# A change to a kernel

A Trainium2 kernel in raw Bass. Each change is traced through the code before it is run; then its result is given, and at the end why.

## The inputs

From the reference program:

~~~python
kernel_name = 'mk_early_fusion_d2_tok_img256_r4_f450c7'
~~~

The reference program's inputs, by name, type and shape:

~~~text
x: float32 [8, 64, 128, 64]
txt: float32 [8, 32, 64]
L0_tok_W: float32 [64, 1152]
L0_attn_w_qkv: float32 [64, 192]
L0_attn_b_qkv: float32 [192]
L0_attn_w_out: float32 [64, 64]
L0_attn_b_out: float32 [64]
L0_ffn_gate_w: float32 [64, 16]
L0_ffn_gate_b: float32 [16]
L0_ffn_w1: float32 [16, 64, 128]
L0_ffn_b1: float32 [16, 128]
L0_ffn_w2: float32 [16, 128, 64]
L0_ffn_b2: float32 [16, 64]
L0_ffn_gamma: float32 [64]
L0_ffn_beta: float32 [64]
L1_attn_E: float32 [64, 256]
L1_attn_Dx: float32 [256, 64]
L1_attn_Dy: float32 [256, 64]
L1_ffn_Wg: float32 [8, 64]
L1_ffn_bg: float32 [8]
L1_ffn_W1: float32 [8, 256, 64]
L1_ffn_b1: float32 [8, 256]
L1_ffn_W2: float32 [8, 64, 256]
L1_ffn_b2: float32 [8, 64]
~~~

## The kernel

This version passes the check below. Parts that the changes do not touch are left out, as marked.

~~~python
from contextlib import ExitStack
import numpy as np
import concourse.bass as bass
from concourse import mybir
from concourse.alu_op_type import AluOpType as ALU
F32 = mybir.dt.float32
BF16 = mybir.dt.bfloat16
U32 = mybir.dt.uint32
ACT = mybir.ActivationFunctionType
AX = mybir.AxisListType
P = 128
B, C, T, V, D = 8, 64, 128, 64, 64
STRIDE, PATCH = 8, 16
WIN = T // STRIDE
TXT = 32
TOK = V * WIN
SEQ = TOK + TXT
NT = -(-SEQ // P)
FULL = SEQ // P
CH = SEQ // 3
NC = SEQ // CH
HEADS, DH = 8, 8
QUAD = 4
HG = HEADS // QUAD
# ... lines 25 to 44 left out
    at = np.arange(NT)[None, :] * P + np.arange(P)[:, None]
# ... lines 46 to 58 left out
class Program:
    def __init__(self, nc, ctx, arg, const, out):
        self.nc, self.ctx, self.arg, self.const, self.out = nc, ctx, arg, const, out
        self.hid = ctx.enter_context(nc.sbuf_tensor("hid", [P, B, NT, D], F32))
        self.eye = ctx.enter_context(nc.sbuf_tensor("eye", [P, P], F32))
# ... lines 64 to 68 left out
        self.sum_scr = nc.dram_tensor("sum_scr", (B, HG, P, SEQ), F32, kind="Internal").ap()
        self.max_scr = nc.dram_tensor("max_scr", (B * HG, PARTS, QUAD * FULL + 1, P), BF16, kind="Internal").ap()
        self.sems, self.sem_ctx = [], ExitStack()
    def sem(self, name):
        self.sems.append(self.sem_ctx.enter_context(self.nc.semaphore(name)))
        return self.sems[-1]
    def software_dma_sem(self, name):
        return self.ctx.enter_context(self.nc.semaphore(name))
    def other_sems(self):
        self.sems, self.sem_ctx, self.kept = [], ExitStack(), (self.sems, self.sem_ctx)
# ... lines 79 to 81 left out
        self.kept = now
# ... lines 83 to 87 left out
    for lo, n in SHARE:
        sp.dma_start(keys[r + lo * DH:r + (lo + n) * DH, :, :],
                     g.qk_scr[b, 1, heads, 0:n, :, :].rearrange("h a d t -> (a d) h t")).then_inc(half_in[b % 2][p], 16)
def set_ones(do, keys, ones_set):
    for p in range(HG):
        rows = keys[64 * p + 32:64 * p + 64, :, :].rearrange("p h t -> p (h t)").bitcast(U32)
        do.memset(rows, 0x3F803F80).then_inc(ones_set, 1)
def tokens_project_stage(g, v_all, first):
# ... lines 96 to 98 left out
    PIECES = 4
# ... lines 100 to 102 left out
    QH = FULL // 2
    consts_in, w_in, txt_in, bias_in = g.sem("consts_in"), g.sem("w_in"), g.software_dma_sem("txt_in"), g.sem("bias_in")
# ... lines 105 to 108 left out
    turned, stored, zeroed, eye_ready, set_up = g.sem("turned"), g.sem("stored"), g.sem("zeroed"), g.sem("eye_ready"), g.sem("set_up")
# ... lines 110 to 117 left out
    with ExitStack() as c:
        sb = lambda n, s, d=F32: c.enter_context(nc.sbuf_tensor(n, s, d))
        ps = lambda n, s: c.enter_context(nc.psum_tensor(n, s, F32))
# ... lines 121 to 127 left out
        cen, xn = sb("a_cen", [P, 2, FULL, D]), sb("a_xn", [P, 2, QH, 2, D])
# ... lines 129 to 139 left out
        block = c.enter_context(nc.Block())
# ... lines 141 to 480 left out
def layernorm_apply(nc, dve, n, src, dst, mv, sems, rows_done, twice=False):
    dve.wait_ge(sems[2], 2 * n + 2)
    for t in range(NT):
        rows = src(t) if not twice else src(t).unsqueeze(1).to_broadcast([P, 2, D])
# ... lines 485 to 496 left out
def attend_stage(g, v_all, own, steps, late_ctx, first):
    nc = g.nc
    NQ = B * HG
    QN = SEQ - TOK
# ... lines 501 to 520 left out
    w_in, biased, den_in, num_in, inverted, inv_sent, inv_in, att_ready, joined = (
# ... lines 522 to 527 left out
    def load_sums(sp, b):
# ... lines 529 to 533 left out
        rows = g.sum_scr[b, :, :, :].rearrange("p (i r) t -> r (p i) t", r=32)
# ... lines 535 to 557 left out
    def project(pe, b, out, out_text):
        r = slice(b % 2 * D, b % 2 * D + D)
        pe.wait_ge(w_in, 48)
        pe.wait_ge(att_ready, b + 1)
        for t in range(FULL):
            nc.tensor.matmul(out[:, t * D:t * D + D], attT[r, t * P:t * P + P], w_out[r, :], start=True, stop=True)
        return nc.tensor.matmul(out_text[0:TXT, 0:D], attT[r, TOK:SEQ], w_out[r, :], start=True, stop=True)
    def add_rows(dve, b, out, out_text):
        dve.wait_ge(biased, B + 1)
        nc.vector.tensor_tensor(g.hid[:, b, 0:FULL, :].rearrange("p t d -> p (t d)"), g.hid[:, b, 0:FULL, :].rearrange("p t d -> p (t d)"),
                                out, ALU.add).then_inc(joined, 1)
        nc.vector.tensor_tensor(g.hid[0:TXT, b, FULL, :], g.hid[0:TXT, b, FULL, :], out_text[0:TXT, 0:D], ALU.add).then_inc(joined, 1)
        dve.wait_ge(joined, 2 * b + 2)
    own["late"] = (load_sums, spread_inverse, invert, divide, project, add_rows)
    with ExitStack() as c:
        sb = lambda n, s, d=F32: c.enter_context(nc.sbuf_tensor(n, s, d))
        ps = lambda n, s: c.enter_context(nc.psum_tensor(n, s, F32))
# ... lines 575 to 579 left out
        def parts_sent(engine):
            for e in range(2):
                for i in range(PARTS):
                    engine.wait_ge(first["sent"][e][i], 16 * (B // 2))
# ... lines 584 to 587 left out
        bias = sb("c_bias", [P, D])
        p_m = ps("b_p_m", [P, 2, 2, 512])
# ... lines 590 to 596 stand in the diff
        TEXT_KEYS, TEXT_ROWS, TEXT_END = FULL_ROWS, FULL_ROWS + 1, FULL_ROWS + 2
# ... lines 598 to 603 left out
        def slot(j, x):
            if j < NQ:
# ... lines 606 to 760 left out
        def _(dve):
# ... lines 762 to 790 left out
            def turned(j):
# ... lines 792 to 801 left out
                else:
                    dve.sem_inc(rows_free, 1)
            nc.vector.memset(p_o[:, :], 0.0).then_inc(sums_clear, 1)
            def join(b):
                X = slot_of[b, JOIN]
                rows_there(X)
                add_rows(dve, b, p_m[:, X % 2, 0, :], p_m[:, X % 2, 1, :])
                dve.sem_inc(rows_free, 1)
            keep_weights, double, untangle, _, keep_gates, _ = scalar_steps(dve, nc.vector.tensor_copy)
            measure, gather, normalise, rank, choose, _ = vector_steps(dve)
            def gate_first_batch():
# ... lines 813 to 815 left out
                normalise(0)
                double(0)
                measure(1)
# ... lines 819 to 825 stand in the diff
                rank(0, 1)
# ... lines 827 to 829 left out
            left = [MS] * NQ
            for X, (j, x) in enumerate(SLOTS):
# ... lines 832 to 848 left out
        def _(pe):
# ... lines 850 to 880 left out
            def rows(j, x):
# ... lines 882 to 891 left out
                elif x == TEXT_KEYS:
                    for y in range(FULL_ROWS):
                        i, t = divmod(y, FULL)
                        bank, at = divmod(y * QN, 512)
# ... lines 896 to 938 left out
            def weigh(j, lo, hi):
# ... lines 940 to 951 left out
                else:
                    slot = (US * j + lo) % PR_RING
                    for t in range(4 if jt < FULL else 1):
                        for i in range(QUAD):
                            at = (t * QUAD + i) * QN if jt < FULL else 0
# ... lines 957 to 963 left out
            pending, block = [], []
            for j in range(NQ):
                b, p = divmod(j, HG)
                pe.wait_ge(max_in[p], MAX_IN * (b + 1))
                lo = 0
                for u in range(US):
# ... lines 970 to 977 left out
                    for step in alone[U]:
                        rows(*step)
# ... lines 980 to 988 stand in the diff
                    if u in LAST:
                        block.append((j, lo, u + 1))
                        lo = u + 1
                    if u in BLOCK_END:
                        for group in pending:
                            weigh(*group)
# ... lines 995 to 1000 stand in the diff
    PR = E // 2
    UN = PR * HALVES
    UB = NC * UN
    GB = UB // 2
    TG = B * GB
    GATES = NC * PR
    XR, HR = 4, 4
    HPC = GB // NC
    HALF_OF = [(0, 0), (0, 1), (1, 0), (1, 1)]
# ... lines 1010 to 1016 stand in the diff
    misc_full, misc_free, looked = g.sem(pre + "misc_full"), g.sem(pre + "misc_free"), g.sem(pre + "looked")
    half_added, both_added = g.sem(pre + "half_added"), g.sem(pre + "both_added")
    gated, hidden_done, relu_done, summed, half_copied, sum_copied, sent = (
# ... lines 1020 to 1034 stand in the diff
    def gate_use(b, j):
        return misc_use["gate", b, j]
    def out_use(b, r):
# ... lines 1038 to 1047 stand in the diff
        b, r = divmod(n, UB)
        a, k = divmod(r, UN)
        return b, a, k // HALVES, k % HALVES
    sb = lambda n, s, d=F32: place[n] if n in place else c.enter_context(nc.sbuf_tensor(pre + n, s, d))
    w1_raw, w1 = sb("w1_raw", [P, PR, H]), sb("w1", [P, PR, H])
# ... lines 1053 to 1069 stand in the diff
        own["xd"] = [place["xd"][:, s, :] for s in range(3)]
    else:
        own["c_wide"], own["xd"] = [[sb("c_wide00", [P, PR, CH])]], [sb("xd0", [P, NT * P])]
    LOADS = 4 + 2 + FULL
    def normal(b):
        return keep[b] if keep is not None else flat[:, :, :]
    def sync_steps(sp):
        def load():
            for q in range(2):
                sp.dma_start(w1_raw[q * D:q * D + D, :, :], w1_arg.rearrange("(r q) d h -> q d r h", q=2)[q, :, :, :]).then_inc(w_in, 16)
            sp.dma_start(less_last[:], g.const["less_last"]).then_inc(w_in, 16)
            for q in range(2):
                sp.dma_start(gw_raw[q * D:q * D + D, :], gate_w).then_inc(w_in, 16)
# ... lines 1083 to 1089 stand in the diff
                sp.dma_start(gw[q * D + D - 1:q * D + D, :], gate_b.rearrange("(a e) -> a e", a=1)).then_inc(b_in, 16)
                sp.dma_start(w1[q * D + D - 1:q * D + D, :, :], b1_arg.rearrange("(r q) h -> q r h", q=2)[q:q + 1, :, :]).then_inc(b_in, 16)
            for f in range(HALVES):
                sp.dma_start(w2[:, :, f, :], w2_arg.rearrange("e (f h) d -> f h e d", h=P)[f, :, :, :]).then_inc(b_in, 16)
            if feed:
# ... lines 1095 to 1102 stand in the diff
                sp.wait_ge(gated, GATES * (b - 1))
                sp.wait_ge(summed, UB * (b - 1))
            for a in chunks:
                cols = slice(a * CH, a * CH + CH)
                for q in range(2):
                    sp.dma_start(own["c_wide"][b % 2][a][q * D:q * D + D, :, :],
                                 c_scr[b, :, cols].rearrange("(r q) t -> q r t", q=2)[q:q + 1, :, :].to_broadcast([D, PR, CH])).then_inc(c_in[b % 2][a], 16)
        def send_out(b):
            sp.wait_ge(misc_free, out_use(b, 1) + 1)
            sp.dma_start(g.out[b, 0:TOK, :].rearrange("(t p) d -> p t d", p=P), acc[b][:, 0:FULL, :]).then_inc(sent, 16)
            sp.dma_start(g.out[b, TOK:SEQ, :], acc[b][0:TXT, FULL, :]).then_inc(sent, 16)
        def main():
            for it in range(B):
                if send and it >= 1:
                    send_out(it - 1)
                if it + 1 < B:
                    spread_out(it + 1)
                    spread_in(it + 1, range(NC))
# ... lines 1121 to 1124 left out
    def pool_steps(pool):
        def clear_biases():
# ... lines 1127 to 1133 stand in the diff
            pool.wait_ge(rstd, 2 * b + 1)
            nc.gpsimd.tensor_tensor(rs[:, 0, :], rs[:, 1, :], g.minus_half[:, :], ALU.pow).then_inc(rstd, 1)
        def main(stale, answers):
            nc.gpsimd.memset(own["yT"][:, SEQ:NT * P], 0.0).then_inc(set_up, 1)
# ... lines 1138 to 1144 left out
            for it in range(B):
                if feed and it == 1:
                    pool.wait_ge(misc_free, join_use() + 1)
# ... lines 1148 to 1158 left out
    def tensor_steps(pe):
        def turn(b, j):
# ... lines 1161 to 1194 stand in the diff
                b, a, pr, f = tile_of(n)
                if n >= 2:
                    pe.wait_ge(relu_done, n - 1)
                pe.wait_ge(gated, n // HALVES + 1)
                for h, q in HALF_OF:
                    r, cols = slice(q * D, q * D + D), f * P + h * D
                    last = nc.tensor.matmul(own["p_z"][h * D:h * D + D, n % 2, q, 0:CH], w1[r, pr, cols:cols + D], own["xg"][r, n // HALVES % XR, :],
                                            start=True, stop=True, skip_group_check=True)
                last.then_inc(hidden_done, 1)
        def second(i):
            for n in (2 * i, 2 * i + 1):
                b, a, pr, f = tile_of(n)
                k = n % UN
                if k == 0:
# ... lines 1209 to 1214 stand in the diff
                                            start=(k == 0), stop=(k == UN - 1), skip_group_check=True)
                last.then_inc(summed, 1)
        def fold_weights():
            pe.wait_ge(w_in, 16 * LOADS)
# ... lines 1219 to 1221 left out
            nc.tensor.matmul(own["fold"][2][:, 0:E], less_last[:, :], gw_raw[:, :], start=True, stop=True).then_inc(folded, 1)
        def keep_warm(n):
            for _ in range(n):
                nc.tensor.matmul(own["p_z"][:, 0, 0, 0:CH], w1[0:D, 0, 0:P], own["xg"][0:D, 0, :], start=True, stop=True)
# ... lines 1226 to 1234 stand in the diff
                    for j, k in enumerate(TURNS):
                        for b in gating(i, k):
                            turn(b, j)
                    for b in gating(i, LOGITS):
                        logits(b)
                    for b in gating(i, KEEP):
                        turn_gates(b)
                    if gi in (4, 5) and it >= 1:
# ... lines 1243 to 1250 stand in the diff
            second(TG - 1)
            keep_warm(2)
# ... lines 1253 to 1256 left out
                keep_warm(5)
        return fold_weights, turn, logits, turn_gates, main
# ... lines 1259 to 1285 stand in the diff
            act.wait_ge(hidden_done, n + 1)
            if n >= HR:
                act.wait_ge(summed, n - HR + 1)
            nc.scalar.activation(own["hidden"][:, n % HR, :, :], own["p_z"][:, n % 2, :, 0:CH], ACT.Relu).then_inc(relu_done, 1)
        def copy_sum(k):
            b, a = divmod(k, NC)
            if a == 0 and b >= 1:
                act.wait_ge(misc_full, out_use(b - 1, 1) + 1)
            act.wait_ge(summed, UN * (k + 1))
            nc.scalar.copy(own["yT"][:, a * CH:a * CH + CH], own["p_y"][:, 0, 0:CH]).then_inc(half_copied, 1)
        def keep_weights():
            act.wait_ge(folded, 1)
            for k in range(2):
                copy(w1[:, :, :].rearrange("p r h -> p (r h)")[:, k * 512:k * 512 + 512], own["fold"][k][:, 0:512]).then_inc(w_copied, 1)
            copy(gw[:, :], own["fold"][2][:, 0:E]).then_inc(w_copied, 1)
# ... lines 1301 to 1319 left out
    def vector_steps(dve):
# ... lines 1321 to 1330 left out
        def normalise(b):
# ... lines 1332 to 1335 left out
            if keep is None and b >= 1:
                dve.wait_ge(doubled, b)
# ... lines 1338 to 1347 stand in the diff
                    nc.vector.max(top[:, t, :], logit[:, t, :]).then_inc(best, 1)
                dve.wait_ge(best, 2 * NT * b + NT)
                nc.vector.tensor_tensor(gap[:, :], top[:, :, 1], top[:, :, 0], ALU.subtract).then_inc(gap_ready, 1)
            if part == 1:
                for t in range(NT):
                    nc.vector.max_index(top_at[:, t, :], top[:, t, :], logit[:, t, :]).then_inc(best, 1)
        def choose(b, part):
            if part == 0:
                dve.wait_ge(w_in, 16 * LOADS)
                dve.wait_ge(best, 2 * NT * b + 2 * NT)
                nc.vector.tensor_copy(at[:, :, :], top_at[:, :, 0:2]).then_inc(step, 1)
                dve.wait_ge(gap_exp, b + 1)
                nc.vector.tensor_scalar(den[:, :], gap_e[:, :], 1.0, None, ALU.add).then_inc(step, 1)
# ... lines 1361 to 1364 left out
                nc.vector.tensor_tensor(is2[:, :, :], number[:, 0:E].unsqueeze(1).to_broadcast([P, NT, E]), wide(at[:, :, 1], E),
# ... lines 1366 to 1368 left out
                nc.vector.tensor_tensor(is1[:, :, :], is1[:, :, :], wide(wt1[:, :], E), ALU.mult).then_inc(step, 1)
            if part == 1:
                dve.wait_ge(step, 9 * b + 7)
# ... lines 1372 to 1401 stand in the diff
            dve.wait_ge(half_copied, k + 1)
            nc.vector.tensor_tensor(own["yT"][:, cols], own["yT"][:, cols], own["p_y"][:, 1, 0:CH], ALU.add).then_inc(sum_copied, 1)
# ... lines 1404 to 1410 stand in the diff
                b, r = divmod(j, GATES)
                a, pr = divmod(r, PR)
# ... lines 1413 to 1415 left out
                nc.vector.tensor_tensor(own["xg"][:, j % XR, :], own["xd"][b % 3][:, a * CH:a * CH + CH], own["c_wide"][b % 2][a][:, pr, :], ALU.mult)\
                    .then_inc(gated, 1)
        def main(answers):
            scale(0)
            for it in range(B):
                for gi in range(GB):
# ... lines 1422 to 1437 left out
                    if feed and i == INVERT_GROUP:
                        invert = own["late"][2]
# ... lines 1440 to 1447 stand in the diff
                    for b in gating(i, -4):
# ... lines 1449 to 1453 left out
                    if feed and it >= 1 and gi == 8:
                        dve.wait_ge(misc_free, out_use(it - 1, 1) + 1)
# ... lines 1456 to 1465 left out
            add_half(NC * B - 1)
            for r in range(2):
                add_out(B - 1, r)
            dve.wait_ge(misc_free, out_use(B - 1, 1) + 1)
        return measure, gather, normalise, rank, choose, main
    def main(chunks, stale, answers=None):
        with ExitStack() as c2:
            sb = lambda n, s: c2.enter_context(nc.sbuf_tensor(pre + n, s, F32))
# ... lines 1474 to 1480 stand in the diff
                own["xd"] = own["xd"] + [sb("xd1", [P, NT * P]), own["spare"][:, PR * CH:PR * CH + NT * P]]
            block = c2.enter_context(nc.Block())
            @block.sync
# ... lines 1484 to 1512 left out
EARLY, LATE_ROW = 2, 32
# ... lines 1514 to 1516 left out
    sb = lambda n, s: c.enter_context(g.nc.sbuf_tensor("f_" + n, s, F32))
# ... lines 1518 to 1520 left out
            "w_in": g.sem("f_w_in"), "step": [g.sem(f"f_step{k}") for k in range(3)],
# ... lines 1522 to 1529 left out
def feed_measure(g, dve, feed, k, b):
    nc, rows = g.nc, g.hid[:, b, :, :] if k == 1 else feed["sums"][b]
# ... lines 1532 to 1544 left out
    nc, mv, step = g.nc, feed["mv"][:, k, :, :], feed["step"][k]
# ... lines 1546 to 1551 left out
    nc, mv, step = g.nc, feed["mv"][:, k, :, :], feed["step"][k]
# ... lines 1553 to 1557 left out
    nc, step, n, x = g.nc, feed["step"][0], FEED_STEPS[0] * b, feed["sums"][b]
# ... lines 1559 to 1574 left out
    nc, step, n, mv = g.nc, feed["step"][2], FEED_STEPS[2] * b, feed["mv"][:, 2, :, :]
# ... lines 1576 to 1582 left out
    sb = lambda n, s: c.enter_context(g.nc.sbuf_tensor("k_" + n, s, F32))
# ... lines 1584 to 1603 left out
def level_of(g, dve, rows, level, bufs, sem, part):
    nc = g.nc
    copied, step, n0 = sem
    scaled, small, total, kept = (bufs[n] for n in ("scaled", "small", "total", "kept"))
# ... lines 1608 to 1641 left out
def drive_block(g, u_all, feed, rate_scr, k, p_sum, own, steps):
# ... lines 1643 to 1646 left out
    joined, summed = g.sem("h_joined"), g.sem("h_summed")
    y_in, y_turned, y_ready = g.sem("h_y_in"), g.sem("h_y_turned"), g.sem("h_y_ready")
    with ExitStack() as c:
        ps = lambda n, s: c.enter_context(nc.psum_tensor("h_" + n, s, F32))
        vT = k["yT"]
        dxT = k["xr"][:, 0, :].rearrange("p (f n) -> p f n", f=2)
        both = [k["a_sb"][:, :, :, :].rearrange("p s t d -> p (s t d)"), k["laT"][:, :]]
# ... lines 1654 to 1658 left out
        block = c.enter_context(nc.Block())
        PIECES = [(0, 4), (4, 8), (8, 9)]
# ... lines 1661 to 1681 left out
        def _(pe):
            def turn(pr, i):
# ... lines 1684 to 1688 left out
                lo, hi = PIECES[i]
# ... lines 1690 to 1701 left out
            def add_up(b):
                pe.wait_ge(joined, b + 1)
                lo, hi, at = (0, EARLY, 0) if b < EARLY else (EARLY, B, 32)
# ... lines 1705 to 1743 left out
        def _(act):
            def keep(pr, i):
                lo, hi = PIECES[i]
# ... lines 1747 to 1775 left out
            keep_weights, _, _, _, _, _ = scalar_steps(act, nc.scalar.copy)
# ... lines 1777 to 1830 left out
def recall_answer_block(g, x_all, vn_all, rate_scr, feed, kb, trio, own, steps):
    nc, hid, arg = g.nc, g.hid, g.arg
    KW = 2 * NC
    scanned, set_up = kb["scanned"], g.sem("k_set_up")
# ... lines 1835 to 1840 left out
    with ExitStack() as c:
        sb = lambda n, s, d=F32: c.enter_context(nc.sbuf_tensor("k_" + n, s, d))
        ps = lambda n, s: c.enter_context(nc.psum_tensor("k_" + n, s, F32))
        tri, fade, pm, xr, state, a_sb, la, laT, yT, v_sb, dyT, eT = (
            kb[n] for n in ("tri", "fade", "pm", "xr", "state", "a_sb", "la", "laT", "yT", "v_sb", "dyT", "eT"))
        a_st, a_mv = sb("a_st", [P, NT, 6]), sb("a_mv", [P, NT, 4])
        at = slice(LATE_ROW, LATE_ROW + B - EARLY)
# ... lines 1848 to 1857 stand in the diff
        block = c.enter_context(nc.Block())
        rows_of = lambda t: P if t < FULL else TXT
        span = lambda t: slice(t * P, t * P + rows_of(t))
        wide = lambda m: m.to_broadcast([P, NT, D])
        @block.sync
# ... lines 1863 to 1902 left out
        def _(pe):
            def score(n):
# ... lines 1905 to 1909 left out
                x, rows = x_all[:, b, :, :], rows_of(t)
# ... lines 1911 to 1919 left out
            def weigh(n):
                b, t = divmod(n, NT)
                rows = rows_of(t)
# ... lines 1923 to 1972 left out
            for n in range(NT * (B + 2)):
# ... lines 1974 to 1978 left out
                if n == 0:
                    pe.wait_ge(set_up, 4)
                    pe.wait_ge(own["w_copied"], 3)
# ... lines 1982 to 1984 left out
                if 1 <= b <= B and t >= 7:
# ... lines 1986 to 1992 stand in the diff
                if b >= 2 and t >= 7 and b != B:
                    answer(b - 2, t - 7)
                if b < B:
# ... lines 1996 to 2007 stand in the diff
            def x_copy(b, t):
# ... lines 2009 to 2012 left out
                nc.scalar.copy(xr[:, m % 2, :], p_t[:, 0:2 * P]).then_inc(x_rows, 1)
            def state_copy(b, t):
                act.wait_ge(stated, FULL * b + t + 1)
                nc.scalar.mul(state[:, :, :].rearrange("p f d -> p (f d)"), p_r[:, 0:2 * D], DECAY ** -2).then_inc(held, 1)
            def laT_copy(b, k):
                act.wait_ge(la_turned, 3 * b + k + 1)
                act.wait_ge(cored, KW * b)
                nc.scalar.copy(laT[0:D, 3 * k * P:3 * k * P + 3 * P], p_y[0:D, 0:3 * P]).then_inc(laT_ready, 1)
# ... lines 2021 to 2026 left out
            def v_copy(b):
# ... lines 2028 to 2031 left out
                nc.scalar.copy(v_sb[:, b % 2, 0:FULL, :], p_v[:, :, :]).then_inc(v_kept, 1)
            _, double, untangle, soften, keep_gates, _ = scalar_steps(act, nc.scalar.copy)
            x_copy(0, 0)
            for n in range(NT * (B + 2)):
                b, t = divmod(n, NT)
                if n == 1:
                    act.wait_ge(kb["level"], LEVEL_STEPS + 1)
                    nc.scalar.mul(late["kept"].rearrange("p (a n) -> p a n", a=NC), late_level, 1.0 / DECAY).then_inc(kb["copied"], 1)
                if n == 6:
                    act.wait_ge(set_up, 4)
                if n + 1 < NT * B and t + 1 != FULL:
                    x_copy(*divmod(n + 1, NT))
                if n == AFTER:
                    act.wait_ge(weighed, NT * 5)
                    act.wait_ge(stated, FULL * 5)
# ... lines 2047 to 2063 stand in the diff
                        state_copy(b, t)
                    if t >= 7:
# ... lines 2066 to 2068 left out
        @block.vector
        def _(dve):
            def mask(n):
                rows = rows_of(n % NT)
# ... lines 2073 to 2075 left out
                nc.vector.tensor_tensor(pm[0:rows, n % 2, 0:rows], p_s[0:rows, n % 2, 0:rows], tri[0:rows, 0:rows], ALU.mult).then_inc(masked, 1)
            def gate(b, k):
                f, a = divmod(k, NC)
                cols = slice(a * CH, a * CH + CH)
# ... lines 2080 to 2110 left out
            for n in range(NT * (B + 2)):
# ... lines 2112 to 2117 left out
                if n == AFTER - 5:
                    gather(0)
                if n == AFTER - 2:
                    normalise(0)
                if n == AFTER:
                    measure(1)
                if n == AFTER + 1:
# ... lines 2125 to 2134 stand in the diff
                if n < 4:
                    level(n)
# ... lines 2137 to 2153 left out
                if b == 2 and t == 7:
                    feed_measure(g, dve, feed, 2, B - 1)
# ... lines 2156 to 2162 stand in the diff
                        a_rows(b - 1, (4, 5, 6, 7, 8))
                    if t == 1:
# ... lines 2165 to 2181 left out
def all_stages(g):
    nc, arg = g.nc, g.arg
    with ExitStack() as c:
        sb = lambda n, s: c.enter_context(nc.sbuf_tensor(n, s, F32))
# ... lines 2186 to 2193 left out
        first = {
            "half_in": [[g.sem(f"b_half_in{s}{q}") for q in range(HG)] for s in range(2)],
            "sent": [[g.sem(f"a_sent{e}{i}") for i in range(PARTS)] for e in range(2)],
            "m3": c2.enter_context(nc.sbuf_tensor("b_m3", [P, QUAD * FULL + 1, 2], F32)),
            "ones_set": [g.sem(f"b_ones_set{s}") for s in range(2)],
        }
        both = c2.enter_context(nc.sbuf_tensor("b_qk0", [P, QUAD * SEQ], F32))
# ... lines 2201 to 2203 left out
        own, first_experts, steps = moe_phase(g, c2, "d_", 16, 128, arg["L0_ffn_w1"], arg["L0_ffn_b1"], arg["L0_ffn_w2"], arg["L0_ffn_b2"],
                                              arg["L0_ffn_gate_w"], arg["L0_ffn_gate_b"], xn_all, xn_all, False, feed, {})
# ... lines 2206 to 2215 left out
        x_all = sb("m_x_all", [P, B, 2, SEQ])
        place = {
            "c_wide": x_all[:, 0:4, :, :].rearrange("p (s r) f t -> p s (r f) t", s=2),
# ... lines 2219 to 2225 stand in the diff
        with ExitStack() as c3:
            buffers = recall_buffers(g, c3, c)
            trio = c3.enter_context(nc.psum_tensor("k_trio", [P, 3, 512], F32))
            drive_block(g, x_all, feed, rate_scr, buffers, trio, own, steps)
            recall_answer_block(g, x_all, vn_all, rate_scr, feed, buffers, trio, own, steps)
# ... lines 2231 to 2260 left out
~~~

## The check

Each version is built for the chip and then run in the instruction-level simulator with its race detector on. The run must end, and the outputs must be finite and agree with the reference within bounds. A version can fail by a data race, a semaphore race, a deadlock, NaN or inf, wrong values, a read of memory that it has not written, or a refusal by the build. The simulator fills memory that was never written with NaN and refuses most reads of bytes that still belong to an earlier tile. The race detector takes semaphore waits and drains, with what follows from them, as order. Queue order serves between TensorE's matmuls and transposes, except in the row-tile case below; on another engine it does not order a compute instruction's write after an earlier compute instruction's read, whatever the distance. It also counts as data races, when nothing orders them, two engines on one PSUM bank and 32-partition quadrant, reads included; two matmuls from different row tiles of one tiling mode into one bank and quadrant; and two Pool instructions in which different Q7 cores both read or both write the same 16 partitions, the cores being counted from each operand's start partition. A wait on an engine's compute instruction covers its earlier compute instructions. Most reads of SBUF or PSUM bytes last written under another tensor's name are refused, padding included.

## Change 1, to the kernel above

~~~diff
--- before.py
+++ after.py
@@ -590,7 +590,7 @@
         p_s = ps("b_p_s", [P, S_RING, 512])
         p_o = ps("b_p_o", [P, 512])
         own["fold"] = (p_m[:, 0, 0, :], p_m[:, 0, 1, :], p_m[:, 1, 0, :])
-        own["p_g"], own["p_l"] = p_m[:, 1, 1, :], p_m[:, 1, 0, :]
+        own["p_w"] = p_m[:, 1, :, :]
         sync_steps, pool_steps, tensor_steps, scalar_steps, vector_steps = steps
         block = c.enter_context(nc.Block())
         TURN, JOIN = MS, MS + 1
@@ -819,7 +819,7 @@
                 gather(1)
                 normalise(1)
                 keep_weights()
-                for k in range(3):
+                for k in range(len(TURN_TILES)):
                     untangle(0, k)
                 double(1)
                 rank(0, 0)
@@ -980,9 +980,9 @@
                     if j == NQ - 1 and u == 4:
                         pe.wait_ge(rows_free, len(SLOTS))
                         fold_weights()
-                    if j == NQ - 1 and u in (8, 11, 14):
+                    if j == NQ - 1 and u in (8, 11):
                         turn_tokens(0, (u - 8) // 3)
-                    if j == NQ - 1 and u == 17:
+                    if j == NQ - 1 and u == 14:
                         logits(0)
                     if j == NQ - 1 and u == 40:
                         turn_gates(0)
@@ -995,6 +995,7 @@
                         pending, block = block, []
             for group in pending:
                 weigh(*group)
+TURN_TILES = [range(0, 5), range(5, NT)]
 def moe_phase(g, c, pre, E, H, w1_arg, b1_arg, w2_arg, b2_arg, gate_w, gate_b, keep, acc, send, feed, place):
     nc, hid = g.nc, g.hid
     HALVES = H // P
@@ -1010,7 +1011,6 @@
     (w_in, set_up, folded, w_copied, b_in, kept, c_sent) = (
         g.sem(pre + n) for n in ("w_in", "set_up", "folded", "w_copied", "b_in", "kept", "c_sent"))
     c_in = [[g.sem(f"{pre}c_in{s}{a}") for a in range(NC)] for s in range(2)]
-    bias_added = g.sem(pre + "bias_added")
     stats, moments, rstd, centred, normed, doubled = (
         g.sem(pre + n) for n in ("stats", "moments", "rstd", "centred", "normed", "doubled"))
     best, step, gap_ready, gap_exp = (g.sem(pre + n) for n in ("best", "step", "gap_ready", "gap_exp"))
@@ -1020,15 +1020,17 @@
         g.sem(pre + n) for n in ("gated", "hidden", "relu", "summed", "half_copied", "sum_copied", "sent"))
     c_scr = nc.dram_tensor(pre + "c_scr", (B, E, SEQ), F32, kind="Internal").ap()
     FIRST_GROUP = [0] + [max(0, (b - 1) * GB - 4) for b in range(1, B)]
-    BIAS_GROUP = [5] + [first + 10 for first in FIRST_GROUP[1:]]
     OUT_GROUP = [(b + 1) * GB + 4 for b in range(B)]
-    TURNS, LOGITS, RANK, CHOOSE, KEEP = (0, 1, 2), 3, 4, (5, 6), 7
+    TURNS, LOGITS, RANK, CHOOSE, KEEP = (0, 1), 2, 3, (4, 5), 7
+    ROWS_OF = [[(t, max(t * P, a * CH) - a * CH, min(t * P + P, a * CH + CH, SEQ) - a * CH, max(t * P, a * CH) - t * P) for t in range(NT)
+                if max(t * P, a * CH) < min(t * P + P, a * CH + CH, SEQ)] for a in range(NC)]
+    base_of = lambda t: t // 4 * D + t * E % D
     INVERT_GROUP, JOIN_GROUP = 2, 9
-    order = [(-1, j, "gate", 0, j) for j in (0, 1, 2, 3, 6)]
+    order = [(-1, j, "gate", 0, j) for j in (0, 1, 2, 3)]
     for b in range(1, B):
-        order += [(FIRST_GROUP[b] + at, 0, "gate", b, j) for j, at in enumerate(TURNS + (LOGITS,))] + [(FIRST_GROUP[b] + KEEP, 0, "gate", b, 6)]
+        order += [(FIRST_GROUP[b] + at, 0, "gate", b, j) for j, at in enumerate(TURNS + (LOGITS, KEEP))]
     for b in range(B):
-        order += [(OUT_GROUP[b] + r, 1, "out", b, r) for r in range(2)] + [(BIAS_GROUP[b], 3, "bias", b, 0)]
+        order += [(OUT_GROUP[b] + r, 1, "out", b, r) for r in range(2)]
     if feed:
         order.append((JOIN_GROUP, 1, "join", B - 1, 0))
     misc_use = {step[2:]: n for n, step in enumerate(sorted(order))}
@@ -1038,10 +1040,6 @@
         return misc_use["out", b, r]
     def join_use():
         return misc_use["join", B - 1, 0]
-    def bias_use(b):
-        return misc_use["bias", b, 0]
-    def biasing(i):
-        return [b for b in range(B) if BIAS_GROUP[b] == i]
     def gating(i, k):
         return [b for b in range(1, B) if FIRST_GROUP[b] + k == i]
     def tile_of(n):
@@ -1053,17 +1051,17 @@
     w2 = sb("w2", [P, E, HALVES, D])
     gw_raw, gw = sb("gw_raw", [P, E]), sb("gw", [P, E])
     less_last = sb("less_last", [P, P])
-    b2 = sb("b2", [FULL * E, FULL, D])
-    cT, cT_text = sb("cT", [FULL * E, P]), sb("cT_text", [E, TXT])
+    b2 = sb("b2", [P, FULL, D])
+    cT, cT_text = sb("cT", [P, 2, P]), sb("cT_text", [D, 2, TXT])
     number = sb("number", [P, EINS])
     st, mv, rs = sb("st", [P, NT, 6]), sb("mv", [P, NT, 2]), sb("rs", [P, 2, NT])
     cen = sb("cen", [P, NT, D])
     flat = sb("flat", [P, NT, D]) if keep is None else None
-    xn = sb("xn", [P, NT, 2, D])
+    xn = sb("xn", [P, NT, D])
     logit = sb("logit", [P, NT, E])
     top, top_at, at = sb("top", [P, NT, 8]), sb("top_at", [P, NT, 8], U32), sb("at", [P, NT, 2])
     gap, gap_e, wt1, wt2, den = (sb(n, [P, NT]) for n in ("gap", "gap_e", "wt1", "wt2", "den"))
-    is1, is2, cw = (sb(n, [P, NT, E]) for n in ("is1", "is2", "cw"))
+    is1, is2, cw = sb("is1", [P, NT, E]), sb("is2", [P, NT, E]), sb("cw", [P, FULL + D // E, E])
     own = {"w_copied": w_copied, "misc_free": misc_free}
     if place:
         own["c_wide"] = [[place["c_wide"][:, s, :, a * CH:a * CH + CH] for a in range(NC)] for s in range(2)]
@@ -1083,7 +1081,7 @@
             sp.dma_start(number[:, :], g.const["number"].to_broadcast([P, EINS])).then_inc(w_in, 16)
             sp.wait_ge(set_up, 1)
             for t in range(FULL):
-                sp.dma_start(b2[t * E:t * E + E, t, :], b2_arg).then_inc(w_in, 16)
+                sp.dma_start(b2[base_of(t):base_of(t) + E, t, :], b2_arg).then_inc(w_in, 16)
         def load_biases():
             sp.wait_ge(w_copied, 3)
             for q in range(2):
@@ -1095,8 +1093,8 @@
                 feed_load(g, sp, feed)
         def spread_out(b):
             sp.wait_ge(kept, 2 * b + 2)
-            sp.dma_start(c_scr[b, :, 0:TOK].rearrange("e (t p) -> t e p", p=P), cT[:, :]).then_inc(c_sent, 16)
-            sp.dma_start(c_scr[b, :, TOK:SEQ], cT_text[:, :]).then_inc(c_sent, 16)
+            sp.dma_start(c_scr[b, :, 0:TOK].rearrange("e (t p) -> t e p", p=P), cT[0:FULL * E, b % 2, :]).then_inc(c_sent, 16)
+            sp.dma_start(c_scr[b, :, TOK:SEQ], cT_text[0:E, b % 2, :]).then_inc(c_sent, 16)
             sp.wait_ge(c_sent, 32 * (b + 1))
         def spread_in(b, chunks):
             if b >= 2:
@@ -1127,7 +1125,8 @@
             nc.gpsimd.memset(b2[:, :, :], 0.0).then_inc(set_up, 1)
         def set_ones(pool):
             pool.wait_ge(set_up, 1)
-            nc.gpsimd.memset(xn[:, :, :, D - 1:D], 1.0).then_inc(set_up, 1)
+            nc.gpsimd.memset(cw[:, NT:, :], 0.0).then_inc(set_up, 1)
+            nc.gpsimd.memset(xn[:, :, D - 1:D], 1.0).then_inc(set_up, 1)
         def rstd_of(b):
             pool.wait_ge(moments, NT * (b + 1))
             nc.gpsimd.tensor_tensor(rs[:, 1, :], mv[:, :, 1], g.eps[:, :], ALU.add).then_inc(rstd, 1)
@@ -1161,34 +1160,48 @@
             pe.wait_ge(misc_free, gate_use(b, j))
             if j == 0:
                 pe.wait_ge(doubled, b + 1)
-            for t in range(4 * j, min(4 * j + 4, NT)):
-                last = nc.tensor.transpose(own["p_g"][:, t % 4 * P:t % 4 * P + P], xn[:, t, :, :].rearrange("p q d -> p (q d)"), g.eye[:])
+            for k, t in enumerate(TURN_TILES[j]):
+                for q, h in HALF_OF:
+                    r = slice(h * D, h * D + D)
+                    last = nc.tensor.matmul(own["p_w"][q * D:q * D + D, h, k * D:k * D + D], xn[r, t, :], g.eye[r, r], start=True, stop=True,
+                                            skip_group_check=True)
             last.then_inc(misc_full, 1)
         def logits(b):
-            pe.wait_ge(misc_free, gate_use(b, 3))
+            pe.wait_ge(misc_free, gate_use(b, 2))
             if b == 0:
                 pe.wait_ge(b_in, 16 * (4 + HALVES))
             for t in range(NT):
-                r, out = slice(t % 2 * D, t % 2 * D + D), (own["p_g"], own["p_l"])[t % 2]
-                last = nc.tensor.matmul(out[:, t // 2 * E:t // 2 * E + E], own["xd"][b % 3][r, t * P:t * P + P], gw[r, :], start=True, stop=True)
+                for h in range(2):
+                    k, r, at = t % 2, slice(t % 2 * D, t % 2 * D + D), t * P + h * D
+                    last = nc.tensor.matmul(own["p_w"][h * D:h * D + D, k, t // 2 * E:t // 2 * E + E], own["xd"][b % 3][r, at:at + D], gw[r, :],
+                                            start=True, stop=True, skip_group_check=True)
             last.then_inc(misc_full, 1)
         def turn_gates(b):
-            pe.wait_ge(misc_free, gate_use(b, 6))
+            pe.wait_ge(misc_free, gate_use(b, 3))
             pe.wait_ge(step, 9 * b + 9)
-            nc.tensor.transpose(own["p_g"][0:FULL * E, 0:P], cw[:, 0:FULL, :].rearrange("p t e -> p (t e)"), g.eye[:])
-            nc.tensor.transpose(own["p_g"][0:E, P:2 * P], cw[:, FULL, :], g.eye[:]).then_inc(misc_full, 1)
-        def weigh_biases(b):
-            pe.wait_ge(misc_free, bias_use(b))
-            pe.wait_ge(kept, 2 * b + 2)
-            nc.tensor.matmul(own["p_g"][:, 0:FULL * D], cT[:, :], b2[:, :, :].rearrange("r t d -> r (t d)"), start=True, stop=True)
-            nc.tensor.matmul(own["p_l"][0:TXT, 0:D], cT_text[:, :], b2[0:E, 0, :], start=True, stop=True).then_inc(misc_full, 1)
+            flat_cw = cw[:, :, :].rearrange("p t e -> p (t e)")
+            for q, h in HALF_OF:
+                r, cols = slice(h * D, h * D + D), q * D % (FULL * E)
+                nc.tensor.matmul(own["p_w"][q * D:q * D + D, h, 0:D], flat_cw[r, cols:cols + D], g.eye[r, r], start=True, stop=True, skip_group_check=True)
+            nc.tensor.matmul(own["p_w"][0:D, 0, D:D + TXT], flat_cw[0:D, FULL * E:FULL * E + D], g.eye[0:D, 0:TXT], start=True, stop=True,
+                             skip_group_check=True).then_inc(misc_full, 1)
+        def add_biases(b, a):
+            if a == 0:
+                pe.wait_ge(kept, 2 * b + 2)
+            for k, (t, lo, hi, at) in enumerate(ROWS_OF[a]):
+                q, h = k % 2, t // 4 % 2
+                r = slice(h * D, h * D + D)
+                rows, block = (cT[r, b % 2, at:at + hi - lo], b2[r, t, :]) if t < FULL else (cT_text[r, b % 2, :], b2[r, 0, :])
+                nc.tensor.matmul(own["p_y"][q * D:q * D + D, h, lo:hi], block, rows, start=False, stop=False, skip_group_check=True)
         def turn_out(b, r):
             pe.wait_ge(misc_free, out_use(b, r))
             if r == 0:
                 pe.wait_ge(sum_copied, NC * (b + 1))
-            for t in range(5) if r == 0 else range(5, NT):
-                bank, k = (own["p_l"], 0) if t == 4 else (own["p_g"], t % 5)
-                last = nc.tensor.transpose(bank[:, k * P:k * P + P], own["yT"][:, t * P:t * P + P], g.eye[:])
+            for k, t in enumerate(TURN_TILES[r]):
+                for h, q in HALF_OF:
+                    rows, at = slice(q * D, q * D + D), t * P + h * D
+                    last = nc.tensor.matmul(own["p_w"][h * D:h * D + D, q, k * D:k * D + D], own["yT"][rows, at:at + D], g.eye[rows, rows],
+                                            start=True, stop=True, skip_group_check=True)
             last.then_inc(misc_full, 1)
         def first(i):
             for n in (2 * i, 2 * i + 1):
@@ -1209,6 +1222,8 @@
                     if n:
                         pe.wait_ge(sum_copied, n // UN)
                 pe.wait_ge(relu_done, n + 1)
+                if k == 1:
+                    add_biases(b, a)
                 for q, h in HALF_OF:
                     r = slice(h * D, h * D + D)
                     last = nc.tensor.matmul(own["p_y"][q * D:q * D + D, h, 0:CH], w2[r, 2 * pr + q, f, :], own["hidden"][r, n % HR, q, :],
@@ -1226,9 +1241,9 @@
         def join_last():
             project = own["late"][4]
             pe.wait_ge(misc_free, join_use())
-            project(pe, B - 1, own["p_g"], own["p_l"]).then_inc(misc_full, 1)
+            project(pe, B - 1, own["p_w"][:, 0, :], own["p_w"][:, 1, :]).then_inc(misc_full, 1)
         def main():
-            pe.wait_ge(set_up, 3)
+            pe.wait_ge(set_up, 4)
             for it in range(B):
                 for gi in range(GB):
                     i = it * GB + gi
@@ -1243,8 +1258,6 @@
                         turn_out(it - 1, gi - 4)
                     if feed and i == JOIN_GROUP:
                         join_last()
-                    for b in biasing(i):
-                        weigh_biases(b)
                     first(i)
                     if i >= 1:
                         second(i - 1)
@@ -1259,27 +1272,27 @@
     def scalar_steps(act, copy):
         def double(b):
             if b >= 1:
-                act.wait_ge(misc_full, gate_use(b - 1, 2) + 1)
+                act.wait_ge(misc_full, gate_use(b - 1, 1) + 1)
             act.wait_ge(normed, b + 1)
-            act.wait_ge(set_up, 2)
-            copy(xn[:, :, :, 0:D - 1], normal(b)[:, :, 0:D - 1].unsqueeze(2).to_broadcast([P, NT, 2, D - 1]))\
-                .then_inc(doubled, 1)
+            act.wait_ge(set_up, 3)
+            copy(xn[:, :, 0:D - 1], normal(b)[:, :, 0:D - 1]).then_inc(doubled, 1)
         def untangle(b, j):
             if j == 0 and b >= 3:
                 act.wait_ge(gated, GATES * (b - 2))
             act.wait_ge(misc_full, gate_use(b, j) + 1)
-            n = 512 if j < 2 else P
-            copy(own["xd"][b % 3][:, 512 * j:512 * j + n], own["p_g"][:, 0:n]).then_inc(misc_free, 1)
+            tiles = TURN_TILES[j]
+            copy(own["xd"][b % 3][:, tiles[0] * P:tiles[0] * P + len(tiles) * P].rearrange("p (t h n) -> p h t n", h=2, n=D),
+                 own["p_w"][:, :, 0:len(tiles) * D].rearrange("p h (t n) -> p h t n", n=D)).then_inc(misc_free, 1)
         def soften(b):
             act.wait_ge(gap_ready, b + 1)
             nc.scalar.activation(gap_e[:, :], gap[:, :], ACT.Exp).then_inc(gap_exp, 1)
         def keep_gates(b):
-            act.wait_ge(misc_full, gate_use(b, 6) + 1)
-            if b:
-                act.wait_ge(c_sent, 32 * b)
-                act.wait_ge(misc_full, bias_use(b - 1) + 1)
-            copy(cT[:, :], own["p_g"][0:FULL * E, 0:P]).then_inc(kept, 1)
-            copy(cT_text[:, :], own["p_g"][0:E, P:P + TXT]).then_inc(kept, 1)
+            act.wait_ge(misc_full, gate_use(b, 3) + 1)
+            if b >= 2:
+                act.wait_ge(c_sent, 32 * (b - 1))
+                act.wait_ge(summed, UB * (b - 1))
+            copy(cT[:, b % 2, :].rearrange("p (h n) -> p h n", h=2), own["p_w"][:, :, 0:D]).then_inc(kept, 1)
+            copy(cT_text[:, b % 2, :], own["p_w"][0:D, 0, D:D + TXT]).then_inc(kept, 1)
             act.wait_ge(kept, 2 * b + 2)
             act.sem_inc(misc_free, 1)
         def relu(n):
@@ -1338,10 +1351,10 @@
             nc.vector.tensor_tensor(normal(b), cen[:, :, :], wide(rs[:, 0, :], D), ALU.mult).then_inc(normed, 1)
         def rank(b, part):
             if part == 0:
-                dve.wait_ge(misc_full, gate_use(b, 3) + 1)
-                for r, bank in enumerate((own["p_g"], own["p_l"])):
+                dve.wait_ge(misc_full, gate_use(b, 2) + 1)
+                for r in range(2):
                     n = (NT + 1 - r) // 2
-                    nc.vector.tensor_copy(logit[:, r::2, :], bank[:, 0:n * E].rearrange("p (t e) -> p t e", e=E)).then_inc(looked, 1)
+                    nc.vector.tensor_copy(logit[:, r::2, :], own["p_w"][:, r, 0:n * E].rearrange("p (t e) -> p t e", e=E)).then_inc(looked, 1)
                 dve.wait_ge(looked, 2 * b + 2)
                 dve.sem_inc(misc_free, 1)
                 for t in range(NT):
@@ -1372,30 +1385,21 @@
                 nc.vector.tensor_tensor(is2[:, :, :], is2[:, :, :], wide(wt2[:, :], E), ALU.mult).then_inc(step, 1)
                 dve.wait_ge(step, 9 * b + 8)
                 if b >= 1:
-                    dve.wait_ge(misc_full, gate_use(b - 1, 6) + 1)
-                nc.vector.tensor_tensor(cw[:, :, :], is1[:, :, :], is2[:, :, :], ALU.add).then_inc(step, 1)
-        def add_biases(b):
-            dve.wait_ge(misc_full, bias_use(b) + 1)
-            dve.wait_ge(doubled, b + 1)
-            rows = acc[b][:, 0:FULL, :]
-            nc.vector.tensor_tensor(rows, rows, own["p_g"][:, 0:FULL * D].rearrange("p (t d) -> p t d", d=D), ALU.add).then_inc(bias_added, 1)
-            nc.vector.tensor_tensor(acc[b][0:TXT, FULL, :], acc[b][0:TXT, FULL, :], own["p_l"][0:TXT, 0:D], ALU.add).then_inc(bias_added, 1)
-            dve.wait_ge(bias_added, 2 * b + 2)
-            dve.sem_inc(misc_free, 1)
+                    dve.wait_ge(misc_full, gate_use(b - 1, 3) + 1)
+                nc.vector.tensor_tensor(cw[:, 0:NT, :], is1[:, :, :], is2[:, :, :], ALU.add).then_inc(step, 1)
         def add_out(b, r):
             dve.wait_ge(misc_full, out_use(b, r) + 1)
-            parts = [(acc[b][:, 0:4, :], own["p_g"]), (acc[b][:, 4:5, :], own["p_l"])] if r == 0 else [(acc[b][:, 5:NT, :], own["p_g"])]
+            tiles = TURN_TILES[r]
+            rows = acc[b][:, tiles[0]:tiles[0] + len(tiles), :]
             for q in range(2):
                 if q == 1:
-                    dve.wait_ge(half_added, 3 * b + 2 + r)
-                for k, (rows, bank) in enumerate(parts):
-                    n = rows.shape[1]
-                    add = nc.vector.tensor_tensor(rows, rows, bank[:, 0:n * P].rearrange("p (t q d) -> p t q d", q=2, d=D)[:, :, q, :], ALU.add)
-                    if q == 0:
-                        add.then_inc(half_added, 1)
-                    else:
-                        add.then_inc(both_added, 1)
-            dve.wait_ge(both_added, 3 * b + 2 + r)
+                    dve.wait_ge(half_added, 2 * b + 1 + r)
+                add = nc.vector.tensor_tensor(rows, rows, own["p_w"][:, q, 0:len(tiles) * D].rearrange("p (t d) -> p t d", d=D), ALU.add)
+                if q == 0:
+                    add.then_inc(half_added, 1)
+                else:
+                    add.then_inc(both_added, 1)
+            dve.wait_ge(both_added, 2 * b + 1 + r)
             dve.sem_inc(misc_free, 1)
         def add_half(k):
             cols = slice(k % NC * CH, k % NC * CH + CH)
@@ -1404,7 +1408,7 @@
         def join_last():
             add_rows = own["late"][5]
             dve.wait_ge(misc_full, join_use() + 1)
-            add_rows(dve, B - 1, own["p_g"][:, :], own["p_l"])
+            add_rows(dve, B - 1, own["p_w"][:, 0, :], own["p_w"][:, 1, :])
             dve.sem_inc(misc_free, 1)
         def scale(i):
             for j in range(2 * i // HALVES, (2 * i + 2) // HALVES):
@@ -1440,8 +1444,6 @@
                         invert(dve, B - 1)
                     if feed and i == JOIN_GROUP:
                         join_last()
-                    for b in biasing(i):
-                        add_biases(b)
                     for part, k in enumerate(CHOOSE):
                         for b in gating(i, k):
                             choose(b, part)
@@ -1474,7 +1476,7 @@
             ps = lambda n, s: c2.enter_context(nc.psum_tensor(pre + n, s, F32))
             own["xg"], own["hidden"], own["yT"] = sb("xg", [P, XR, CH]), sb("hidden", [P, HR, 2, CH]), sb("yT", [P, NT * P])
             p_z, own["p_y"] = ps("p_z", [P, 2, 2, 512]), ps("p_y", [P, 2, 512])
-            own["p_g"], own["p_l"], own["p_z"] = ps("p_g", [P, 512]), ps("p_l", [P, 512]), p_z
+            own["p_w"], own["p_z"] = ps("p_w", [P, 2, 512]), p_z
             if not place:
                 own["c_wide"] = [own["c_wide"][0] + [sb(f"c_wide0{a}", [P, PR, CH]) for a in (1, 2)],
                                  [sb(f"c_wide1{a}", [P, PR, CH]) for a in (0, 1)] + [own["spare"][:, 0:PR * CH].rearrange("p (r n) -> p r n", r=PR)]]
@@ -1848,10 +1850,11 @@
         late_level = trio[at, :, 0:CH]
         late = {"scaled": yT[at, 0, 0:SEQ], "small": yT[at, 1, 0:SEQ], "kept": laT[at, 0:SEQ],
                 "total": v_sb[at, :, :, :].rearrange("p s t d -> p (s t d)")}
-        p_s, p_t, p_r = ps("p_s", [P, 2, 512]), ps("p_t", [P, 512]), ps("p_r", [P, 512])
+        p_s, p_w = ps("p_s", [P, 2, 512]), ps("p_w", [P, 2, 512])
+        p_t, p_r = p_w[:, 0, :], p_w[:, 1, :]
         p_a = ps("p_a", [P, FULL, D])
         p_v, p_last, p_y = trio[:, 0, :].rearrange("p (t d) -> p t d", d=D), trio[:, 1, :], trio[:, 2, :]
-        own["p_g"], own["p_l"] = p_t, p_r
+        own["p_w"] = p_w
         sync_steps, pool_steps, tensor_steps, scalar_steps, vector_steps = steps
         core_bank = lambda b, k: p_s[:, 0, :] if b >= B - 2 and k % 2 else p_y
         AFTER = NT * B
@@ -1986,7 +1989,7 @@
                     turn_la(b - 1, t - 7)
                 if b >= 2 and t == 0:
                     turn_la(b - 2, 2)
-                if n == AFTER + 9:
+                if n == AFTER + 8:
                     turn_gates(0)
                 if b >= 2 and 1 <= t <= KW:
                     core(b - 2, t - 1)
@@ -1996,12 +1999,12 @@
                     weigh(n)
                     if t < FULL:
                         keep_state(b, t)
-                if AFTER + 2 <= n <= AFTER + 4:
+                if AFTER + 2 <= n <= AFTER + 3:
                     if n == AFTER + 2:
                         pe.wait_ge(x_rows, FULL * B)
                         pe.wait_ge(held, FULL * B)
                     turn_tokens(0, n - AFTER - 2)
-                if n == AFTER + 5:
+                if n == AFTER + 4:
                     logits(0)
         @block.scalar
         def _(act):
@@ -2047,17 +2050,17 @@
                     act.wait_ge(gated, KW * 5)
                     laT_copy(B - 2, 2)
                     double(0)
-                if AFTER + 2 <= n <= AFTER + 4:
+                if AFTER + 2 <= n <= AFTER + 3:
                     untangle(0, n - AFTER - 2)
                 if n == AFTER + 10:
                     double(1)
-                if n == AFTER + 7:
+                if n == AFTER + 6:
                     soften(0)
                 if 1 <= b <= B and t >= 7:
                     laT_copy(b - 1, t - 7)
                 if b >= 2 and t == 0 and b != B:
                     laT_copy(b - 2, 2)
-                if n == AFTER + 9:
+                if n == AFTER + 8:
                     keep_gates(0)
                 if b < B:
                     if t < FULL:
@@ -2125,10 +2128,10 @@
                     gather(1)
                 if n == AFTER + 9:
                     normalise(1)
-                if n == AFTER + 7:
+                if n == AFTER + 6:
                     rank(0, 1)
                     choose(0, 0)
-                if n == AFTER + 8:
+                if n == AFTER + 7:
                     choose(0, 1)
                 if n + 1 < NT * B:
                     mask(n + 1)
@@ -2156,7 +2159,7 @@
                     feed_gather(g, dve, feed, 2, B - 1)
                 if 2 <= b < B + 2 and 1 <= t <= KW:
                     gate(b - 2, t - 1)
-                if n == AFTER + 6:
+                if n == AFTER + 5:
                     rank(0, 0)
                 if 1 <= b <= B:
                     if t == 0:
@@ -2219,7 +2222,7 @@
             "xd": xn_twos[:, 0:3, :, :, :].rearrange("p s t q d -> p s (t q d)"),
             "flat": vn_all[:, 0, :, :],
             "cen": vn_all[:, 1, :, :],
-            "xn": x_all[:, 4, :, :].rearrange("p f t -> p (f t)")[:, 0:NT * 2 * D].rearrange("p (t q d) -> p t q d", q=2, d=D),
+            "xn": x_all[:, 4, :, :].rearrange("p f t -> p (f t)")[:, 0:NT * D].rearrange("p (t d) -> p t d", d=D),
         }
         own, second_experts, steps = moe_phase(g, c, "n_", 8, 256, arg["L1_ffn_W1"], arg["L1_ffn_b1"], arg["L1_ffn_W2"], arg["L1_ffn_b2"],
                                                arg["L1_ffn_Wg"], arg["L1_ffn_bg"], None, [g.hid[:, b, :, :] for b in range(B)], True, None, place)
~~~

### Trace

1. Inventory, in diff order.
- Attend stage: `own["p_w"] = p_m[:, 1, :, :]` replaces `p_g` (bank 1,1) and `p_l` (bank 1,0). `fold` still uses (0,0), (0,1) and (1,0).
- Attend DVE: `untangle` runs twice instead of three times. Attend PE: turns at u=8 and 11, `logits(0)` at u=14.
- `TURN_TILES` is 5 + 4 tiles. `bias_added`, the bias uses and the DVE `add_biases` go.
- The schedule becomes TURNS (0,1), LOGITS 2, RANK 3, CHOOSE (4,5), KEEP 7. `ROWS_OF` and `base_of` are new.
- `b2`, `cT` and `cT_text` are reshaped, `xn` is no longer doubled, and `cw` is padded.
- The b2 DMA and `spread_out` index the new shapes. Pool zeroes the pad of `cw`, so `set_up` reaches 4.
- `turn`, `logits`, `turn_gates` and `turn_out` become 64x64 matmuls into two banks. PE `add_biases` accumulates into `p_y`.
- `double`, `untangle`, `keep_gates`, `rank`, `choose`, `add_out` and the joins use `p_w`.
- Recall block: `p_t` and `p_r` are halves of `p_w`, and steps move one or two slots earlier. `xn` in `place` shrinks.

2. Geometry. SEQ = 1056, NT = 9, FULL = 8, CH = 352. In `turn`, `for q, h in HALF_OF` reads rows h*64 and writes bank h, quadrants from q*64, columns k*64 up to 320. Row tile h always meets bank h, so no two row tiles share a bank. `logits` pairs row tile k with bank k, and `turn_out` pairs rows q with bank q. These pairings hold.

3. Bias arithmetic. With E=16, `base_of(t)` = 16t, and `cols = q*D % 128` gives 0 and 64, so cT row 16t+e is right. With E=8, cols is 0 for both q, so rows 64..127 repeat rows 0..63; `base_of(4)` = 64+32 = 96 matches row 64+8*4. `ROWS_OF[1]` is t=2 (0:32 at 96), t=3 (32:160), t=4 (160:288), t=5 (288:352 at 0), which totals 352. Chunk 2 ends with t=8 at 320:352. For the text tile, h = 8//4%2 = 0, using `cT_text[0:64]` against `b2[0:64,0,:]`, nonzero only in rows 0:E. The 64 columns from FULL*E exist: the padded width is 128 for E=8 and 192 for E=16.

4. Is the accumulation sound? `add_biases` runs at k == 1, after the k == 0 matmuls with `start=True` wrote 0:CH in all four (q, h) parts. The Trainium skill's PSUM page says a write without first_mm adds where the bit is set. Those bits are set. Row tile h goes to bank h here too, and yT plus `add_out` sum both q and both h. This is right.

5. Reuse of cT. `keep_gates(2)` waits `c_sent` ≥ 32 and `summed` ≥ 24. Batch 0's last second half is issued in group 12, and `keep_gates(2)` stands at group 8+7 = 15. No cycle arises. PE needs kept ≥ 2b+2 at group 12b+1: for b=1, keep is at group 7 against 13; for b=7, group 75 against 85.

6. Misc order. A middle period holds gate 3 at offset 3, outs at 4 and 5, gates at 8, 9 and 10. At group 9, PE does `turn(2,1)` and then the join, as in the sorted order. `half_added` thresholds 2b+1+r match one increment per part.

7. Pad of `cw`: the Pool memset is increment 2 of `set_up`. `double` waits 3, and PE waits `doubled` in `turn`, so the pad precedes `turn_gates`. `set_up` ≥ 4 covers yT's memset.

8. Attend stage, bank p_m(1,0). Who uses it, in order? At j = NQ-1, u = 4, `fold_weights()` writes `own["fold"][2][:, 0:E]` = p_m(1,0) and increments `folded`. DVE reads it in `keep_weights`: `copy(gw[:, :], own["fold"][2][:, 0:E]).then_inc(w_copied, 1)`. Before the change, the next PE write there was `logits(0)` through `p_l`, behind `misc_free` ≥ 3, hence behind three DVE untangles that follow `keep_weights()`, and behind `b_in`, whose loads wait `w_copied` ≥ 3.

9. After the change, at u = 8, `turn(0, 0)` writes `own["p_w"][q*D:..., h, ...]`. With h = 0 this is p_m(1,0), columns 0:320, which covers `fold[2]`'s 0:16. Its waits are `misc_free` ≥ `gate_use(0,0)`, and the order starts with (-1, 0, "gate", 0, 0), so ≥ 0, always met; and `doubled` ≥ 1.

10. Does `doubled` cover the fold copy? On DVE the order is `normalise(0)`, `double(0)`, `measure(1)`, `gather(1)`, `normalise(1)`, `keep_weights()`, `untangle(0, k)`. `double(0)` precedes `keep_weights()`, so its increment says nothing about the later copy. `rows_free` was waited on before `fold_weights`, so it covers nothing after it either.

11. Could another PE wait between u = 4 and u = 8 cover it? The printed lines between the fold call and the turn hold none. Lines 970 to 977 are left out; the wait needed would be on `w_copied`, a later DVE step or something behind them such as `b_in`, and before the change no PE step at u = 5 to 8 needed one, since `turn` used bank (1,1) alone. No printed line closes this.

12. Consequence: PE may write p_m(1,0) while DVE reads it, or before it has. The PSUM page says a TensorE write and a VectorE read of one bank and quadrant must be kept apart. The race detector needs only the missing order. If PE wins, `gw` also takes token values.

13. Recall block: the fold is done well before, by `pe.wait_ge(own["w_copied"], 3)` at n == 0, and `turn_tokens(0, 0)` at AFTER+2 waits `x_rows` and `held` in full, so both halves of `p_w` are free. `logits` at +4, rank at +5, `soften` and the second rank at +6, `choose(0,1)` at +7 and `turn_gates` at +8 follow in order. PSUM remains 8 banks: 3+2+2+1 here, and 4+2+2 in the expert phase.

14. Weighing: the arithmetic, bits and counts hold. The one fault found is the first turn in the attend stage, which now covers the bank of `fold[2]` with no wait behind `keep_weights`. It is unordered on every schedule, so the forecast is a data race on p_m(1,0) between the PE matmul of `turn(0,0)` and the DVE copy into `gw`.

Verdict before the run: it fails with a data race (chance of passing: 6 in 100).

### Result

The version failed with a data race.

~~~text
PsumBankConflict: PSUM bank conflict (core 0): PE WRITE(b_p_m) and the earlier DVE READ(b_p_m) both use PSUM bank 2, partitions 0-31, and nothing orders them: the earlier instruction is DVE instruction #918 and engine PE is only synchronized with DVE instructions through #895.
Prior Instruction I-6762 : DVE TensorCopy out=[dt.float32@d_gw_set:[[16, 128], [1, 16]]] in=[dt.float32@b_p_m_set+1024:[[2048, 128], [1, 16]]]  update:S[d_w_copied]++1
Current Instruction I-15971 :  PE Matmult wait:S[d_doubled]>=1 out=[dt.float32@b_p_m_set+1024:[[2048, 64], [1, 64]]] in=[dt.float32@eye_set:[[128, 64], [1, 64]], dt.float32@d_xn_set:[[576, 64], [1, 64]]] start_tensor_calc=True stop_tensor_calc=True tile_size=(64, 64) tile_position=(0, 0) 
~~~

## Trying a fix

Steps 9 and 10 found it: PSUM bank 2 is `p_m[:, 1, 0, :]`, read by DVE #918, the copy of `fold[2]` into `gw`. The PE matmul of `turn(0, 0)` waits only for `d_doubled` >= 1, reaching DVE #895. The repair tried here puts `keep_weights()` before the increment that PE already awaits.

~~~diff
--- before.py
+++ after.py
@@ -815,9 +815,9 @@
                 gather(0)
                 normalise(0)
+                keep_weights()
                 double(0)
                 measure(1)
                 gather(1)
                 normalise(1)
-                keep_weights()
                 for k in range(len(TURN_TILES)):
                     untangle(0, k)
~~~

With `keep_weights()` ahead of `double(0)` on DVE, the wait for `doubled` covers all three fold copies before the first turn writes either half of `p_w`. No count changes. `folded` comes from PE at u = 4, before PE needs `doubled` at u = 8, so the move adds no printed cycle. The `w_copied` wait of the bias loads is met no later in DVE order. The remaining risk is a second fault in the new banks that this early stop hid. Chance of passing: 85 in 100.

The patched version passed the check.

The patched version passed in the simulator and was not run on a chip. The patch cures the race: the `doubled` increment now follows the fold copies, so the existing PE wait orders them. All of the change stays. What it gives up is `double(0)`, `measure(1)`, `gather(1)` and `normalise(1)` on DVE before `folded`. A PE wait for `w_copied` ≥ 3 before the turn at `u == 8` is another place to mend.

## Why change 1 failed

The rule that decides the case is that two engines are kept apart on one PSUM bank and quadrant; it stands in the check and in the Trainium skill's PSUM page. Before the change, the first later write to the fold bank was `logits(0)`, held by `misc_free` ≥ 3 and `b_in`, both behind the copy into `gw`. A chip could be harmed: an overlap raises `PSUM_COLLISION` with wrong data, and a turn that runs first puts token values in `gw`.

The trace in hindsight. Steps 8 to 10 decided it, and they hold. Two details of step 1 do not. It lists `double` and `choose` among the steps that use `p_w`, but `double` writes `xn` and `choose` writes `cw`, and neither touches `p_w`. And in the recall block no step moves two slots. Each retimed step (`logits`, `rank`, `choose`, `soften`, `turn_gates`, `keep_gates`) moves one slot earlier, and the third turn and untangle are gone. The forecast rests on neither. The recount gives the same values: 352 columns in `ROWS_OF[1]`, `base_of(4)` = 96, padded widths 128 and 192, groups 75 against 85, and eight banks in the recall block and in the expert phase.

Step 11 rested partly on left-out lines between `u = 4` and `u = 8`; the message settles that doubt, since PE was synchronized only through #895. The patched version still has the PE bias accumulation, the double-buffered `cT` and the recall schedule, so the closures of steps 3 to 7 and 13 stand in the simulator.

To carry over. To carry over: when a scratch area in PSUM is widened to a second bank, list every other alias of that bank, here among others `own["fold"][2]`, and check that the first new write waits, directly or through a chain of other waits, on something that each other engine's last access to that bank, or a later compute instruction or an explicit drain of that engine, increments, not on an earlier step of the same engine.
